# A change to a kernel

A Trainium2 kernel in raw Bass. Each change is traced through the code before it is run; then its result is given, and at the end why.

## The inputs

From the reference program:

~~~python
kernel_name = 'mk_prb_d1_jaxref_r4_bb15a5'
~~~

The reference program's inputs, by name, type and shape:

~~~text
L0_attn_x: float32 [2, 2048, 256]
L0_attn_w_down_q: float32 [128, 256]
L0_attn_w_down_kv: float32 [128, 256]
L0_attn_w_up_q: float32 [1024, 128]
L0_attn_w_up_k: float32 [1024, 128]
L0_attn_w_up_v: float32 [1024, 128]
L0_attn_w_out: float32 [256, 1024]
L0_attn_ln_scale: float32 [256]
L0_attn_ln_bias: float32 [256]
L0_ffn_router_w: float32 [256, 16]
L0_ffn_w_gate_up: float32 [16, 256, 512]
L0_ffn_w_down: float32 [16, 256, 256]
~~~

## The kernel

This version passes the check below. Parts that the changes do not touch are left out, as marked.

~~~python
from contextlib import ExitStack
import concourse.bass as bass
import numpy as np
from concourse import mybir
ALU = mybir.AluOpType
ACT = mybir.ActivationFunctionType
AX = mybir.AxisListType
F32 = mybir.dt.float32
F32R = mybir.dt.float32r
U32 = mybir.dt.uint32
P = 128
B, S, D = 2, 2048, 256
H, DH = 16, 64
E, F = 16, 256
LATENT = 128
TOKENS = B * S
TILES = TOKENS // P
CH = 512
CT = CH // P
KD = D // P
KT = S // P
QC = S // CH
EPS = 1e-5
SCALE = 1.0 / 8.0
PAIRS = B * H // 2
CHOICES = 2
SLOT_TILES = 80
assert SLOT_TILES >= CHOICES * TOKENS // P + E - 1
def need(eng, semaphore, value):
    if isinstance(value, int) and value <= 0:
        return
    eng.wait_ge(semaphore, value)
def within(n, total):
    return not isinstance(n, int) or 0 <= n < total
class Memory:
    def __init__(self, nc, ctx):
        self.nc, self.ctx = nc, ctx
    def sb(self, name, shape, dtype=F32):
        return self.ctx.enter_context(self.nc.sbuf_tensor(name, shape, dtype))
    def bank(self, name):
        return self.ctx.enter_context(self.nc.psum_tensor(name, [P, CH], F32))
    def sem(self, name):
        return self.ctx.enter_context(self.nc.semaphore(name))
def phase_norm(nc, x, wdq, wdkv, wuv, router, ln_scale, ln_bias, identity, iota, earlier, iota_tiles,
               v_scratch, xn_scratch, acc_scratch, slot_rows, cT, slots, weights, tile_expert):
    chunks = TOKENS // CH
    with ExitStack() as ctx:
# ... lines 48 to 73 left out
        ident = m.sb("ident", [P, P])
# ... lines 75 to 128 left out
        def rolled(eng, step):
            for n in range(4):
                step(n // 2, n % 2)
            with eng.Fori(2, chunks // 2) as i:
                for u in range(2):
                    step(i, u)
            step(chunks // 2, 0)
# ... lines 136 to 350 left out
        def _(pe):
            pe.wait_ge(weights_in, 16 * 10)
            def router_logits(n, v):
                need(pe, routed_out, n - 1)
                pe.wait_ge(evac_x, KD * n)
                for j in range(CT):
                    for k in range(KD):
                        mm = nc.tensor.matmul(c_bank[0][:, j * E:(j + 1) * E], xnT_c[v][:, k, j * P:(j + 1) * P],
# ... lines 359 to 366 left out
            def step(i, u):
# ... lines 368 to 374 left out
                if within(n - 1, chunks):
                    need(pe, routed_out, n if last else n - 1)
                    pe.wait_ge(evac_h, KD * n)
                    for c, w in enumerate((wdq_sb, wdkv_sb)):
                        for k in range(KD):
                            mm = nc.tensor.matmul(c_bank[c][:, :], w[:, k, :], hT_c[v][:, k, :], start=(k == 0), stop=(k == KD - 1))
                        mm.then_inc(latent, 1)
                if within(n, chunks):
                    for which, (src, done, evac) in enumerate(((xn[u], norm1, evac_x), (xn2[u], norm2, evac_h))):
                        pe.wait_ge(done, CT * (n + 1))
                        for k in range(KD):
                            need(pe, evac, KD * (n - 1) + k + 1)
                            for j in range(CT):
                                mm = nc.tensor.transpose(t_bank[2 * which + k][:, j * P:(j + 1) * P],
                                                         src[:, j, k * P:(k + 1) * P], ident[:, :])
                            mm.then_inc(turned, 1)
                if within(n - 1, chunks):
# ... lines 392 to 396 left out
                    for j in range(CT):
                        for half in range(2):
                            need(pe, v_out, VN * (n - 1) + 2 * (j - 1) + half + 1)
                            nc.tensor.matmul(v_bank[half][:, :], c_c[v][:, 1, j * P:(j + 1) * P],
                                             wuv_sb[:, half * CH:(half + 1) * CH], start=True, stop=True).then_inc(v_done, 1)
            rolled(pe, step)
def phase_experts(nc, w_gu, w_dn, w_qk, cos_t, sin_t, identity, xn_scratch, slot_rows, y_rows, qk_scratch,
                  cT, slots, tile_expert):
    PER = 16
# ... lines 406 to 408 left out
    with ExitStack() as ctx:
# ... lines 410 to 413 left out
        ident = m.sb("ident2", [P, P])
# ... lines 415 to 437 left out
        w_in = [m.sem(f"w_in{u}") for u in range(2)]
# ... lines 439 to 458 left out
        def rolled(eng, step):
            def turn(i, tiles):
                for j in range(PER):
                    step(PER * i + j, i, j, tiles)
            turn(0, False)
            with eng.Fori(1, FIRST // PER) as i:
                turn(i, False)
            turn(FIRST // PER, True)
            with eng.Fori(FIRST // PER + 1, STEPS // PER - 1) as i:
                turn(i, True)
            turn(STEPS // PER - 1, True)
            for j in range(3):
                step(STEPS + j, STEPS // PER, j, True)
# ... lines 472 to 474 left out
        def _(sp):
            def load_pair(pair, u):
                sp.dma_start(qk_sb[u][:, :, :], w_qk[pair % (H // 2)]).then_inc(w_in[u], 16)
# ... lines 478 to 483 left out
            sp.dma_start(ident[:, :], identity).then_inc(tables_in, 16)
            def step(s, i, j, tiles):
                u = j // 8 % 2
                f = s - FIRST
                if tiles and isinstance(f, int) and f == 0:
                    for n in range(STAGES):
                        sp.wait_ge(scattered[n], 16 * CHOICES * TILES // STAGES)
                    load_rows(0, i, j)
                    load_rows(1, i, j + 1)
                if within(s, STEPS):
                    if j % 8 == 2 and (not isinstance(i, int) or 2 * i + u + 1 < PAIRS):
                        need(sp, pr_done, 16 * (2 * i + u))
                        sp.sem_inc(passed2, 1)
                        load_pair(2 * i + u + 1, 1 - u)
                    at = slice(CH * (j % 4), CH * (j % 4 + 1))
                    sp.wait_ge(hi_done, s + 1)
                    sp.dma_start(qk_scratch[2 * i + u][:, 2 * (j % 8 // 4), at], hi[j % 2][:, :].bitcast(F32)).then_inc(stored[j % 2], 16)
                    sp.wait_ge(lo_done, s + 1)
                    sp.dma_start(qk_scratch[2 * i + u][:, 2 * (j % 8 // 4) + 1, at], lo[j % 2][:, :].bitcast(F32)).then_inc(stored[j % 2], 16)
                if tiles and within(f, SLOT_TILES) and within(f + 2, SLOT_TILES):
                    load_rows(f + 2, i, j)
                if tiles and within(f - 3, SLOT_TILES):
                    sp.wait_ge(y_set, f - 2)
                    sp.dma_start(y_rows.rearrange("(t p) d -> t p d", p=P)[f - 3], y[(j - 3) % 2][:, :]).then_inc(y_kept[(j - 3) % 2], 16)
# ... lines 508 to 512 left out
        def _(pe):
            def step(s, i, j, tiles):
# ... lines 515 to 520 left out
                if within(s, STEPS):
                    if j % 8 == 0:
                        pe.wait_ge(w_in[u], 16 * (i + 1))
# ... lines 524 to 531 left out
                if within(f, SLOT_TILES):
# ... lines 533 to 535 left out
                    for k in range(KD):
                        mm = nc.tensor.transpose(xt_bank[:, P * k:P * (k + 1)], rows[j % 2][:, P * k:P * (k + 1)], ident[:, :])
                    mm.then_inc(xt_done, 1)
                if within(f - 2, SLOT_TILES):
                    pe.wait_ge(gated_set, f - 1)
                    need(pe, gt_set, f - 2)
                    for k in range(F // P):
                        mm = nc.tensor.transpose(gt_bank[:, P * k:P * (k + 1)], gated[j % 2][:, P * k:P * (k + 1)], ident[:, :])
                    mm.then_inc(gt_done, 1)
                if within(f - 1, SLOT_TILES):
# ... lines 546 to 548 left out
                    for k in range(KD):
                        mm = nc.tensor.matmul(gu_bank[(j - 1) % 2][:, :], rowsT[(j - 1) % 2][:, k, :],
                                              gu_sb[:, bass.ds(gu_expert, 1), k, :].rearrange("p e f -> p (e f)"),
                                              start=(k == 0), stop=(k == KD - 1))
                    mm.then_inc(g_done, 1)
                if within(f - 3, SLOT_TILES):
                    pe.wait_ge(gt_set, f - 2)
                    need(pe, y_set, f - 3)
                    for k in range(F // P):
                        mm = nc.tensor.matmul(y_bank[:, 0:D], gatedT[(j - 3) % 2][:, k, :],
                                              dn_sb[:, bass.ds(dn_expert, 1), k, :].rearrange("p e d -> p (e d)"),
                                              start=(k == 0), stop=(k == F // P - 1))
                    mm.then_inc(y_done, 1)
            rolled(pe, step)
        @block.scalar
        def _(act):
            act.wait_ge(tables_in, 48)
            act.wait_ge(w_in[0], 16)
            def step(s, i, j, tiles):
                f = s - FIRST
                if not tiles and (not isinstance(i, int) or i > 0) and j % 2 == 0:
                    e = PER // 2 * (i - 1) + j // 2
                    act.dma_start(gu_sb[:, bass.ds(e, 1), :, :], w_gu[:, bass.ds(e, 1), :, :]).then_inc(experts_in, 16)
                    act.dma_start(dn_sb[:, bass.ds(e, 1), :, :], w_dn[:, bass.ds(e, 1), :, :]).then_inc(experts_in, 16)
                if within(s - 1, STEPS):
# ... lines 574 to 577 left out
                    nc.scalar.activation(hi[v][:, :], rot[v][:, :], ACT.Copy).then_inc(hi_done, 1)
                if tiles and within(f - 2, SLOT_TILES):
                    act.wait_ge(gt_done, f - 1)
                    need(act, y_done, f - 3)
                    nc.scalar.activation(gatedT[j % 2][:, :, :], gt_bank[:, 0:F].rearrange("p (k t) -> p k t", t=P), ACT.Copy).then_inc(gt_set, 1)
# ... lines 583 to 588 left out
        def _(dve):
            dve.wait_ge(tables_in, 48)
            def step(s, i, j, tiles):
                f = s - FIRST
                if within(s, STEPS):
                    need(dve, rot_done, s - 1)
                    at = slice(CH * (j % 4), CH * (j % 4 + 1))
                    for n, (out, table) in enumerate(((by_cos[j % 2], cos_sb), (by_sin[j % 2], sin_sb))):
                        dve.wait_ge(pr_done, 2 * s + n + 1)
                        nc.vector.tensor_tensor(out[:, :], pr_bank[n][:, :], table[:, at], ALU.mult).then_inc(mul_done, 1)
# ... lines 599 to 603 left out
                if tiles and within(f, SLOT_TILES):
                    dve.wait_ge(xt_done, f + 1)
                    need(dve, g_done, f - 1)
                    nc.vector.tensor_copy(rowsT[j % 2][:, :, :], xt_bank[:, 0:D].rearrange("p (k t) -> p k t", t=P)).then_inc(xt_set, 1)
                if within(s, STEPS):
# ... lines 609 to 611 left out
                    nc.vector.tensor_tensor(rot[j % 2][:, :], by_cos[j % 2][:, :], by_sin[j % 2][:, :], ALU.add).then_inc(rot_done, 1)
                if tiles and within(f - 1, SLOT_TILES):
                    dve.wait_ge(silu_done, f)
                    need(dve, gt_done, f - 2)
                    nc.vector.tensor_tensor(gated[(j - 1) % 2][:, :], silu[(j - 1) % 2][:, :], gu_bank[(j - 1) % 2][:, F:2 * F], ALU.mult
                                            ).then_inc(gated_set, 1)
                if tiles and within(f - 3, SLOT_TILES):
                    dve.wait_ge(y_done, f - 2)
                    need(dve, y_kept[(j - 3) % 2], 16 * uses(i, j - 3))
                    nc.vector.tensor_copy(y[(j - 3) % 2][:, :], y_bank[:, 0:D]).then_inc(y_set, 1)
            rolled(dve, step)
        @block.gpsimd
        def _(pool):
            def scatter(n):
                u = n % STAGES
                pool.wait_ge(staged[u], 16 * (n // STAGES + 1))
                for t in range(CT):
                    for choice in range(CHOICES):
                        at = CT * n + t
                        nc.gpsimd.indirect_dma_start(slot_rows, bass.IndirectOffsetOnAxis(ap=slots[:, choice, at:at + 1], axis=0),
                                                     stage[u][:, t, :], None).then_inc(scattered[u], 16)
            for n in range(TILES // CT):
                u = n % STAGES
                if n >= STAGES:
                    pool.wait_ge(scattered[u], 16 * CHOICES * CT * (n // STAGES))
                pool.dma_start(stage[u][:, :, :], xn_scratch[n].rearrange("(j p) d -> p j d", p=P)).then_inc(staged[u], 16)
                if n > 0:
# ... lines 639 to 691 stand in the diff
        rsum_set = m.sem("rsum_set")
        norm_done = m.sem("norm_done")
        op_done = m.sem("op_done")
        acc_done3 = m.sem("acc_done3")
        out_done = m.sem("out_done")
        acc_in = m.sem("acc_in")
        slot_set = m.sem("slot_set")
        fetched = [m.sem(f"fetched{n}") for n in range(CHOICES)]
# ... lines 700 to 767 stand in the diff
            out_t = out.rearrange("(t p) d -> p t d", p=P)
            for n in range(B * QC):
                last = GROUPS // B * (n // QC + 1) - QC + n % QC
                tiles = slice(CT * n, CT * (n + 1))
                sp.wait_ge(acc_done3, 2 * (last + 1))
                sp.wait_ge(mixed, CHOICES * CT * (n + 1))
                sp.dma_start(out_t[:, tiles, :], acc[:, tiles, :]).then_inc(out_done, 16)
# ... lines 775 to 975 stand in the diff
        return nc.dram_tensor(name, shape, F32).ap()
    v_scratch = scratch("v_scratch", (TOKENS // CH, P, H, CT, DH))
    qk_scratch = scratch("qk_scratch", (PAIRS, P, 4, S))
    xn_scratch = scratch("xn_scratch", (TOKENS // CH, CH, D))
    acc_scratch = scratch("acc_scratch", (P, TILES, D))
    slot_rows = scratch("slot_rows", (SLOT_TILES * P, D))
    y_rows = scratch("y_rows", (SLOT_TILES * P, D))
    with ExitStack() as ctx:
        slots = ctx.enter_context(nc.sbuf_tensor("slots", [P, CHOICES, TILES], U32))
        weights = ctx.enter_context(nc.sbuf_tensor("weights", [P, CHOICES, TILES], F32))
        with ExitStack() as inner:
            cT = inner.enter_context(nc.sbuf_tensor("cT", [P, 2, TOKENS], F32))
            tile_expert = inner.enter_context(nc.sbuf_tensor("tile_expert", [1, SLOT_TILES], mybir.dt.int32))
            phase_norm(nc, x, wdq, wdkv, wuv, router, ln_scale, ln_bias, identity, iota, earlier, iota_tiles,
                       v_scratch, xn_scratch, acc_scratch, slot_rows, cT, slots, weights, tile_expert)
            phase_experts(nc, w_gu, w_dn, w_qk, cos_t, sin_t, identity, xn_scratch, slot_rows, y_rows, qk_scratch,
                          cT, slots, tile_expert)
        phase_attention(nc, identity, row_mask, w_out, qk_scratch, v_scratch, acc_scratch, y_rows, slots, weights, out)
def rotary_tables():
    inv_freq = 1.0 / 10000.0 ** (np.arange(0, DH, 2, dtype=np.float32) / DH)
    freqs = np.outer(np.arange(S, dtype=np.float32), inv_freq)
    cos = np.concatenate([np.cos(freqs), np.cos(freqs)], -1)[:, ::2]
    sin = np.concatenate([np.sin(freqs), np.sin(freqs)], -1)[:, ::2]
    c, s = cos.T.astype(np.float32), sin.T.astype(np.float32)
# ... lines 1000 to 1039 left out
~~~

## The check

Each version is built for the chip and then run in the instruction-level simulator with its race detector on. The run must end, and the outputs must be finite and agree with the reference within bounds. A version can fail by a data race, a semaphore race, a deadlock, NaN or inf, wrong values, a read of memory that it has not written, or a refusal by the build. The simulator fills memory that was never written with NaN and refuses most reads of bytes that still belong to an earlier tile.

## Change 1, to the kernel above

~~~diff
--- before.py
+++ after.py
@@ -639,53 +639,64 @@
                     scatter(n - 1)
             scatter(TILES // CT - 1)
 def phase_attention(nc, identity, row_mask, w_out, qk_scratch, v_scratch, acc_scratch, y_rows, slots, weights, out):
-    CHUNKS = PAIRS * 8
-    GROUPS = CHUNKS // 2
-    PER = 16
-    ST = 16
-    KM = DH + CT
-    Q_LOAD, K_LOAD, V_LOAD = 6 * 16, 4 * 16, 10 * 16
+    GROUPS = PAIRS * QC
+    BATCH = 2
+    BATCHES = KT // BATCH
+    PER = 2 * QC * BATCHES
+    TOTAL = GROUPS * BATCHES
+    LEAD = BATCHES + 1
+    RING = 8
+    HALF = KT // 2
+    PAIRS_B = PAIRS // B
     ADDS = (6, 7)
     AFTER = ({0: 1, 1: 1, 3: 2, 4: 3, 5: 4, 6: 5, 7: 6}, {0: 1, 1: 2, 3: 3, 4: 4, 5: 5, 6: 6, 7: 7})
+    K_LOAD, V_LOAD = 16, 16 * QC
     with ExitStack() as ctx:
         m = Memory(nc, ctx)
-        q_hh = [m.sb(f"q_hh{u}", [P, S], F32R) for u in range(2)]
-        q_lm = [m.sb(f"q_lm{u}", [KM, S], F32R) for u in range(2)]
-        k_hl = [[m.sb(f"k_hl{w}{u}", [P, S], F32R) for u in range(2)] for w in range(2)]
-        k_h1 = [[m.sb(f"k_h1{w}{u}", [KM, S], F32R) for u in range(2)] for w in range(2)]
-        v_sb = [[m.sb(f"v_sb{w}{u}", [P, KT, DH]) for u in range(2)] for w in range(2)]
+        q_hl = m.sb("q_hl", [P, 2, S], F32R)
+        k_hl = [m.sb(f"k_hl{w}", [P, 2, S], F32R) for w in range(2)]
+        v_sb = [m.sb(f"v_sb{w}", [P, 2, KT, DH]) for w in range(2)]
         acc = m.sb("acc", [P, TILES, D])
         slot_now = [m.sb(f"slot_now{n}", [P, 1], U32) for n in range(CHOICES)]
         y_in = [m.sb(f"y_in{n}", [P, D]) for n in range(CHOICES)]
-        w_out_sb = m.sb("w_out_sb", [P, H // 2, D])
-        probs = m.sb("probs", [P, 8, CH])
+        w_pair = [m.sb(f"w_pair{w}", [P, D]) for w in range(2)]
+        probs = m.sb("probs", [P, 2 * RING, CH])
         pair_sum = m.sb("pair_sum", [P, 2, CH])
         sums = [m.sb(f"sums{n}", [P, 2, CH]) for n in range(2)]
+        o_raw = [m.sb(f"o_raw{n}", [P, CH]) for n in range(2)]
+        l_turned = m.sb("l_turned", [P, CH // 32, 32])
+        l_inv = m.sb("l_inv", [P, CH // 32])
         rsum = m.sb("rsum", [P, CH])
         normed = [m.sb(f"normed{n}", [P, CH]) for n in range(2)]
-        maxes = [m.sb(f"maxes{n}", [P, CT, 4]) for n in range(2)]
-        neg_max = [m.sb(f"neg_max{n}", [P, KM]) for n in range(2)]
+        maxes = [m.sb(f"maxes{n}", [P, 2, CT, 4]) for n in range(2)]
+        neg_max = m.sb("neg_max", [P, 2, DH])
+        row_max = [m.sb(f"row_max{n}", [P, CH], F32R) for n in range(2)]
         ident = m.sb("ident3", [P, P])
-        mask_sb = m.sb("mask_sb", [KM, CT, P])
-        ones_sb = m.sb("ones_sb", [P, DH])
-        s_bank = [m.bank(f"s_bank{n}") for n in range(2)]
-        a_bank = [m.bank(f"a_bank{n}") for n in range(2)]
-        o_bank = [m.bank(f"o_bank{n}") for n in range(2)]
-        m_bank = [m.bank(f"m_bank{n}") for n in range(2)]
+        mask_sb = m.sb("mask_sb", [P, CT, P])
+        ones_row = m.sb("ones_row", [P, P], F32R)
+        ones_sum = m.sb("ones_sum", [P, DH])
+        def wide(name, banks):
+            return ctx.enter_context(nc.psum_tensor(name, [P, banks, CH], F32))
+        s_bank = [wide(f"s_bank{n}", 2) for n in range(BATCH)]
+        a_bank = wide("a_bank", 2)
+        o_bank = m.bank("o_bank")
+        m_bank = m.bank("m_bank")
         consts_in = m.sem("consts_in")
         consts_set = m.sem("consts_set")
-        blank_set = m.sem("blank_set")
+        mask_clear = m.sem("mask_clear")
         q_in = [m.sem(f"q_in{n}") for n in range(QC)]
         k_in = [m.sem(f"k_in{w}") for w in range(2)]
         v_in = [m.sem(f"v_in{w}") for w in range(2)]
+        w_in = [m.sem(f"w_in3_{w}") for w in range(2)]
         s_done = m.sem("s_done")
         exp_done = m.sem("exp_done")
         a_done = m.sem("a_done")
-        max_done = [m.sem(f"max_done{n}") for n in range(2)]
+        max_done = m.sem("max_done")
         negmax_set = m.sem("negmax_set")
         row_done = m.sem("row_done")
         row_set = m.sem("row_set")
         pv_done = m.sem("pv_done")
+        o_out = m.sem("o_out")
         pair_done = m.sem("pair_done")
         add_done = m.sem("add_done")
         l_done = m.sem("l_done")
@@ -700,68 +711,69 @@
         passed3, passed4 = m.sem("passed3"), m.sem("passed4")
         mixed = m.sem("mixed")
         block = ctx.enter_context(nc.Block())
-        def rolled(eng, chunk):
+        def rolled(eng, batch):
             def turn(i, cs):
                 for c in cs:
-                    chunk(PER * i + c, i, c)
-            turn(-1, (PER - 3, PER - 2, PER - 1))
+                    batch(PER * i + c, i, c)
+            turn(-1, range(PER - LEAD, PER))
             turn(0, range(PER))
-            with eng.Fori(1, CHUNKS // PER - 1) as i:
+            with eng.Fori(1, TOTAL // PER - 1) as i:
                 turn(i, range(PER))
-            turn(CHUNKS // PER - 1, range(PER))
-            turn(CHUNKS // PER, (0, 1))
-        def group(i, c):
-            return PER // 2 * i + c // 2
+            turn(TOTAL // PER - 1, range(PER))
+            turn(TOTAL // PER, range(BATCHES))
         def ahead(i, c, n):
             return i + (c + n) // PER, (c + n) % PER
+        def group(i, c):
+            return 2 * QC * i + c // BATCHES
         def adds(i, c, n):
-            return PER // 2 * sum(ADDS) * i + sum(ADDS) * (c // 2) + ADDS[0] * (c % 2) + AFTER[c % 2][n]
+            half = c * BATCH // HALF
+            return sum(ADDS) * (2 * QC * i + half // 2) + ADDS[0] * (half % 2) + AFTER[half % 2][n]
         @block.sync
         def _(sp):
             def load_q(pair, n):
                 at = slice(CH * n, CH * (n + 1))
-                for u in range(2):
-                    src = qk_scratch[pair][DH * u:DH * (u + 1), :, at]
-                    for dst, kind in ((q_hh[u][0:DH, at], 0), (q_hh[u][DH:P, at], 0), (q_lm[u][0:DH, at], 1)):
-                        sp.dma_start(dst.bitcast(F32), src[:, kind, :]).then_inc(q_in[n], 16)
+                sp.dma_start(q_hl[:, :, at].bitcast(F32), qk_scratch[pair][:, 0:2, at]).then_inc(q_in[n], 16)
             def load_k(pair, w):
-                for u in range(2):
-                    src = qk_scratch[pair][DH * u:DH * (u + 1), :, :]
-                    for half in range(2):
-                        sp.dma_start(k_hl[w][u][DH * half:DH * (half + 1), :].bitcast(F32), src[:, 2 + half, :]).then_inc(k_in[w], 16)
+                sp.dma_start(k_hl[w][:, :, :].bitcast(F32), qk_scratch[pair][:, 2:4, :]).then_inc(k_in[w], 16)
             def load_v(pair, w):
-                b, pair_of_b = pair // (H // 2), pair % (H // 2)
-                for u in range(2):
-                    sp.dma_start(k_h1[w][u][0:DH, :].bitcast(F32), qk_scratch[pair][DH * u:DH * (u + 1), 2, :]).then_inc(v_in[w], 16)
-                    for c in range(QC):
-                        sp.dma_start(v_sb[w][u][:, CT * c:CT * (c + 1), :],
-                                     v_scratch[QC * b + c][:, bass.ds(2 * pair_of_b + u, 1), :, :].rearrange("p h j d -> p (h j) d")
-                                     ).then_inc(v_in[w], 16)
+                b, pair_of_b = pair // PAIRS_B, pair % PAIRS_B
+                for c in range(QC):
+                    sp.dma_start(v_sb[w][:, :, CT * c:CT * (c + 1), :].rearrange("p h j d -> p h (j d)"),
+                                 v_scratch[QC * b + c][:, bass.ds(2 * pair_of_b, 2), :, :].rearrange("p h j d -> p h (j d)")
+                                 ).then_inc(v_in[w], 16)
+            def load_w(pair, w):
+                sp.dma_start(w_pair[w][:, :], w_out.rearrange("(h p) n -> h p n", p=P)[pair % PAIRS_B]).then_inc(w_in[w], 16)
             load_q(0, 0)
             load_k(0, 0)
-            load_q(0, 1)
             sp.dma_start(ident[:, :], identity).then_inc(consts_in, 16)
-            sp.dma_start(mask_sb[DH:KM, :, :], row_mask.rearrange("m (t q) -> m t q", q=P)).then_inc(consts_in, 16)
+            sp.wait_ge(mask_clear, 1)
+            sp.sem_inc(passed4, 1)
+            for u in range(2):
+                sp.dma_start(mask_sb[DH * u:DH * u + CT, :, :], row_mask.rearrange("m (t q) -> m t q", q=P)).then_inc(consts_in, 16)
+            for n in (1, 2, 3):
+                load_q(0, n)
             load_v(0, 0)
-            sp.dma_start(w_out_sb[:, :, :], w_out.rearrange("(h p) n -> p h n", p=P)).then_inc(consts_in, 16)
+            load_w(0, 0)
             sp.dma_start(acc[:, :, :], acc_scratch).then_inc(acc_in, 16)
-            for n in (2, 3):
-                load_q(0, n)
             load_k(1, 1)
             load_v(1, 1)
+            load_w(1, 1)
             def turn(i, last):
                 for w in range(2):
                     if last and w == 1:
                         return
                     for n in range(QC):
-                        sp.wait_ge(s_done, 16 * (PER * i + 8 * w + 2 * n + 2))
+                        sp.wait_ge(s_done, KT * (2 * QC * i + QC * w + n + 1))
                         sp.sem_inc(passed4, 1)
                         load_q(2 * i + w + 1, n)
                     if not last:
-                        sp.wait_ge(pv_done, 8 * (PER * i + 8 * w + 8))
+                        sp.wait_ge(pv_done, KT * (2 * QC * i + QC * w + QC))
                         sp.sem_inc(passed4, 1)
                         load_k(2 * i + w + 2, w)
                         load_v(2 * i + w + 2, w)
+                        sp.wait_ge(op_done, 2 * (2 * QC * i + QC * w + QC))
+                        sp.sem_inc(passed4, 1)
+                        load_w(2 * i + w + 2, w)
             with sp.Fori(0, PAIRS // 2 - 1) as i:
                 turn(i, False)
             turn(PAIRS // 2 - 1, True)
@@ -775,201 +787,240 @@
             sp.wait_ge(out_done, 16 * B * QC)
         @block.tensor
         def _(pe):
-            def scores_T(k, i, c, n):
-                w, u, q = c // 8, n % 2, CH * (c // 2 % QC)
-                tile = 8 * (c % 2) + n // 2
+            def maxima(i, c, j):
+                i, c = ahead(i, c, LEAD)
+                g8, s = c // BATCHES, BATCH * (c % BATCHES) + j
+                w, slot = g8 // QC, g8 % QC
+                q, keys = CH * slot + P * (s // 4), CH * (s % 4)
+                if s == 0 and slot == 0:
+                    pe.wait_ge(k_in[w], K_LOAD * (i + 1))
+                if s == 0:
+                    pe.wait_ge(q_in[slot], 16 * (2 * i + w + 1))
+                need(pe, max_done, BATCH * (PER * i + c) + j)
+                for u in range(2):
+                    head = slice(DH * u, DH * (u + 1))
+                    mm = nc.tensor.matmul(a_bank[:, u, :], q_hl[head, 0, q:q + P], k_hl[w][head, 0, keys:keys + CH],
+                                          start=True, stop=True)
+                mm.then_inc(a_done, 1)
+            def scores(t, i, c, j):
+                g8, tile = c // BATCHES, BATCH * (c % BATCHES) + j
+                w, q = g8 // QC, CH * (g8 % QC)
                 keys = slice(P * tile, P * (tile + 1))
-                if n == 0 and c % 8 == 0:
-                    pe.wait_ge(v_in[w], V_LOAD * (i + 1))
-                if n == 0 and c % 2 == 0:
-                    pe.wait_ge(row_set, k + 2)
-                need(pe, exp_done, 16 * k + n - 1)
-                nc.tensor.matmul(s_bank[n % 2][:, :], k_hl[w][u][:, keys], q_hh[u][:, q:q + CH], start=True, stop=False)
-                nc.tensor.matmul(s_bank[n % 2][:, :], k_h1[w][u][:, keys], q_lm[u][:, q:q + CH], start=False, stop=True
-                                 ).then_inc(s_done, 1)
-            def scores(k, i, c, n):
-                i, c = ahead(i, c, 3)
-                w, u, slot = c // 8, c % 2, c // 2 % QC
-                q = CH * slot + P * (n // 4)
-                if n == 0 and c % 8 == 0:
-                    pe.wait_ge(k_in[w], K_LOAD * (i + 1))
-                if n == 0 and c % 2 == 0:
-                    pe.wait_ge(q_in[slot], Q_LOAD * (2 * i + w + 1))
-                need(pe, max_done[n % 2], 8 * (k + 3) + n // 2)
-                nc.tensor.matmul(a_bank[n % 2][:, :], q_hh[u][:, q:q + P], k_hl[w][u][:, CH * (n % 4):CH * (n % 4 + 1)],
-                                 start=True, stop=True).then_inc(a_done, 1)
-            def values(k, i, c, pair):
-                if pair == 0 and c % 2 == 0:
-                    need(pe, norm_done, group(i, c) - 1)
-                pe.wait_ge(exp_done, 16 * k + 2 * pair + 2)
+                need(pe, exp_done, BATCH * t + j - 1)
+                for k_part, q_part in ((0, 0), (1, 0), (0, 1)):
+                    for u in range(2):
+                        head = slice(DH * u, DH * (u + 1))
+                        nc.tensor.matmul(s_bank[j][:, u, :], k_hl[w][head, k_part, keys], q_hl[head, q_part, q:q + CH],
+                                         start=(k_part == 0 and q_part == 0), stop=False)
+                if tile == 0:
+                    pe.wait_ge(row_set, group(i, c) + 1)
                 for u in range(2):
-                    mm = nc.tensor.matmul(o_bank[c // 2 % 2][DH * u:DH * (u + 1), :], v_sb[c // 8][u][:, 8 * (c % 2) + pair, :],
-                                          probs[:, (2 * pair + u) % 8, :], start=(c % 2 == 0 and pair == 0),
-                                          stop=(c % 2 == 1 and pair == 7))
+                    head = slice(DH * u, DH * (u + 1))
+                    mm = nc.tensor.matmul(s_bank[j][:, u, :], ones_row[head, :], row_max[g8 % 2][head, :], start=False, stop=True)
+                mm.then_inc(s_done, 1)
+            def values(t, i, c, j):
+                g8, tile = c // BATCHES, BATCH * (c % BATCHES) + j
+                w, n = g8 // QC, BATCH * t + j
+                if tile == 0:
+                    need(pe, o_out, group(i, c))
+                    if g8 % QC == 0:
+                        pe.wait_ge(v_in[w], V_LOAD * (i + 1))
+                pe.wait_ge(exp_done, n + 1)
+                for u in range(2):
+                    mm = nc.tensor.matmul(o_bank[DH * u:DH * (u + 1), :], v_sb[w][:, u, tile, :],
+                                          probs[:, 2 * ((BATCH * c + j) % RING) + u, :], start=(tile == 0), stop=(tile == KT - 1))
                 mm.then_inc(pv_done, 1)
-            def output(k, i, c, half):
-                i, c = ahead(i, c, -3)
-                pair = (2 * i + c // 8) % (H // 2)
-                pe.wait_ge(norm_done, group(i, c) + 1)
-                need(pe, row_set, min(k + 3, CHUNKS) if isinstance(k, int) else k + 3)
+            def denominators(g, g8):
+                pe.wait_ge(add_done, sum(ADDS) * g)
+                for u in range(2):
+                    mm = nc.tensor.matmul(m_bank[DH * u:DH * (u + 1), :], ones_sum[:, :], sums[(g8 - 1) % 2][:, u, :],
+                                          start=True, stop=True)
+                mm.then_inc(l_done, 1)
+            def output(g, i, g8, half):
+                i1, w = (i, (g8 - 1) // QC) if g8 > 0 else (i - 1, 1)
+                if half == 0:
+                    if (g8 - 1) % QC == 0:
+                        pe.wait_ge(w_in[w], 16 * (i1 + 1))
+                    pe.wait_ge(norm_done, g)
+                else:
+                    pe.wait_ge(acc_done3, 2 * g - 1)
                 for t in range(2):
-                    tile = slice(P * (2 * half + t), P * (2 * half + t + 1))
-                    mm = nc.tensor.matmul(m_bank[half][:, D * t:D * (t + 1)], normed[c // 2 % 2][:, tile],
-                                          w_out_sb[:, bass.ds(pair, 1), :].rearrange("p h n -> p (h n)"), start=True, stop=True)
+                    for u in range(2):
+                        q = P * (2 * half + t) + DH * u
+                        mm = nc.tensor.matmul(m_bank[DH * u:DH * (u + 1), D * t:D * (t + 1)], normed[(g8 - 1) % 2][:, q:q + DH],
+                                              w_pair[w][:, :], start=True, stop=True)
                 mm.then_inc(op_done, 1)
-            def chunk(k, i, c):
-                g = group(i, c)
-                for pair in range(8):
-                    for n in (2 * pair, 2 * pair + 1):
-                        if within(k, CHUNKS):
-                            scores_T(k, i, c, n)
-                        if within(k + 3, CHUNKS):
-                            scores(k, i, c, n)
-                    if pair < 2 and within(k - 1, CHUNKS):
-                        values(k - 1, *ahead(i, c, -1), pair + 6)
-                    if pair >= 2 and within(k, CHUNKS):
-                        values(k, i, c, pair - 2)
-                    if pair in (3, 4) and c % 2 == 1 and within(g - 1, GROUPS):
-                        output(k, i, c, pair - 3)
-                    if pair == 3 and c % 2 == 0 and within(g - 1, GROUPS):
-                        pe.wait_ge(add_done, sum(ADDS) * g)
-                        need(pe, acc_done3, 2 * (g - 1))
-                        for u in range(2):
-                            mm = nc.tensor.matmul(m_bank[1][DH * u:DH * (u + 1), :], ones_sb[:, :], sums[(c // 2 - 1) % 2][:, u, :],
-                                                  start=True, stop=True)
-                        mm.then_inc(l_done, 1)
-                    if pair == 0 and within(k + 2, CHUNKS):
-                        if isinstance(k, int) and k == -2:
-                            pe.wait_ge(consts_in, 48)
-                            pe.wait_ge(consts_set, 6)
-                            pe.wait_ge(blank_set, 3)
-                        pe.wait_ge(negmax_set, k + 3)
-                        need(pe, row_set, k + 2)
-                        need(pe, acc_done3, 2 * (g - 2) + 1)
-                        nc.tensor.transpose(m_bank[0][0:KM, 0:P], neg_max[c % 2][:, :], ident[:, :]).then_inc(row_done, 1)
-            rolled(pe, chunk)
+            def maxima_rows(g):
+                if isinstance(g, int) and g == -1:
+                    pe.wait_ge(consts_in, 48)
+                    pe.wait_ge(consts_set, 4)
+                pe.wait_ge(negmax_set, g + 2)
+                need(pe, acc_done3, 2 * g)
+                for u in range(2):
+                    mm = nc.tensor.matmul(m_bank[DH * u:DH * (u + 1), 0:P], neg_max[:, u, :], ident[:, :], start=True, stop=True)
+                mm.then_inc(row_done, 1)
+            def batch(t, i, c):
+                g, g8, b = group(i, c), c // BATCHES, c % BATCHES
+                if within(t + LEAD, TOTAL):
+                    maxima(i, c, 0)
+                if within(t, TOTAL):
+                    scores(t, i, c, 0)
+                    scores(t, i, c, 1)
+                if within(t + LEAD, TOTAL):
+                    maxima(i, c, 1)
+                if b == 2 and within(g - 1, GROUPS):
+                    denominators(g, g8)
+                if b in (4, 6) and within(g - 1, GROUPS):
+                    output(g, i, g8, (4, 6).index(b))
+                if b == 7 and within(g + 1, GROUPS):
+                    maxima_rows(g)
+                if within(t, TOTAL):
+                    values(t, i, c, 0)
+                    values(t, i, c, 1)
+            rolled(pe, batch)
         @block.scalar
         def _(act):
-            def chunk(k, i, c):
-                for n in range(ST):
-                    if within(k, CHUNKS):
-                        if n % 2 == 0:
-                            need(act, pv_done, 8 * k + n // 2 - 3)
-                        if n % 2 == 0 and (n >= 8 or not isinstance(k, int) or k > 0):
-                            before, pair = (k, n // 2 - 4) if n >= 8 else (k - 1, n // 2 + 4)
-                            if pair in (2, 3):
-                                act.wait_ge(pair_done, before + 1)
-                            else:
-                                act.wait_ge(add_done, adds(*(ahead(i, c, 0) if n >= 8 else ahead(i, c, -1)), pair))
-                        act.wait_ge(s_done, 16 * k + n + 1)
-                        nc.scalar.activation(probs[:, n % 8, :], s_bank[n % 2][:, :], ACT.Exp, scale=SCALE).then_inc(exp_done, 1)
-            rolled(act, chunk)
+            def batch(t, i, c):
+                g, g8, b = group(i, c), c // BATCHES, c % BATCHES
+                if b == 0 and within(g - 1, GROUPS):
+                    act.wait_ge(pv_done, KT * g)
+                    need(act, norm_done, g - 2)
+                    nc.scalar.activation(o_raw[(g8 - 1) % 2][:, :], o_bank[:, :], ACT.Copy).then_inc(o_out, 1)
+                if not within(t, TOTAL):
+                    return
+                for j in range(BATCH):
+                    n, pair = BATCH * t + j, (BATCH * c + j) % RING
+                    i1, c1 = ahead(i, c, -RING // BATCH)
+                    if within(t - RING // BATCH, TOTAL):
+                        act.wait_ge(pv_done, n - RING + 1)
+                        if pair in (2, 3):
+                            act.wait_ge(pair_done, 2 * 2 * QC * i1 + c1 * BATCH // HALF + 1)
+                        else:
+                            act.wait_ge(add_done, adds(i1, c1, pair))
+                    act.wait_ge(s_done, n + 1)
+                    nc.scalar.activation(probs[:, 2 * pair:2 * pair + 2, :], s_bank[j][:, :, :], ACT.Exp, scale=SCALE
+                                         ).then_inc(exp_done, 1)
+            rolled(act, batch)
         @block.vector
         def _(dve):
-            for n in range(2):
-                nc.vector.memset(neg_max[n][:, :], 0.0).then_inc(blank_set, 1)
-            nc.vector.memset(ones_sb[:, :], 1.0).then_inc(blank_set, 1)
-            dve.wait_ge(blank_set, 3)
-            def add_output(k, i, c, half):
-                g = group(i, c) - 1
+            nc.vector.memset(neg_max[:, :, :], 0.0).then_inc(consts_set, 1)
+            nc.vector.memset(ones_sum[:, :], 1.0).then_inc(consts_set, 1)
+            dve.wait_ge(consts_set, 2)
+            def maxima(i, c, j):
+                i, c = ahead(i, c, LEAD)
+                g8, s = c // BATCHES, BATCH * (c % BATCHES) + j
+                k = BATCH * (PER * i + c) + j
+                dve.wait_ge(a_done, k + 1)
+                nc.vector.tensor_reduce(maxes[g8 % 2][:, :, s // 4, s % 4:s % 4 + 1], a_bank[:, :, :], AX.X, ALU.max
+                                        ).then_inc(max_done, 1)
+                if s == KT - 1:
+                    g = group(i, c)
+                    dve.wait_ge(max_done, KT * (g + 1))
+                    need(dve, row_done, g)
+                    nc.vector.tensor_reduce(neg_max[:, :, 0:CT], maxes[g8 % 2][:, :, :, :], AX.X, ALU.max, negate=True
+                                            ).then_inc(negmax_set, 1)
+            def mix_experts(g, i, g8):
+                choice, tile = g8 % 2, 4 * i + g8 // 2
                 if isinstance(g, int) and g == 0:
                     dve.wait_ge(acc_in, 16)
-                i1, c1 = ahead(i, c, -3)
-                tile = TILES // B * (i1 // (PAIRS // B // 2)) + CT * (c1 // 2 % QC) + 2 * half
+                dve.wait_ge(fetched[choice], 16 * (tile + 1))
+                need(dve, acc_done3, 2 * (g - 1))
+                need(dve, mixed, g)
+                at = acc[:, bass.ds(tile, 1), :].rearrange("p t d -> p (t d)")
+                nc.vector.scalar_tensor_tensor(at, y_in[choice][:, :], weights[:, choice, bass.ds(tile, 1)], at, ALU.mult, ALU.add
+                                               ).then_inc(mixed, 1)
+            def sum_pairs(i, c):
+                half = c * BATCH // HALF
+                n = 2 * 2 * QC * i + half
+                dve.wait_ge(exp_done, HALF * n + 4)
+                if not isinstance(n, int) or n > 0:
+                    i1, c1 = ahead(i, c, -HALF // BATCH)
+                    dve.wait_ge(add_done, adds(i1, c1, 3))
+                nc.vector.tensor_tensor(pair_sum[:, :, :], probs[:, 4:6, :], probs[:, 6:8, :], ALU.add).then_inc(pair_done, 1)
+            def invert(g):
+                dve.wait_ge(l_done, g)
+                need(dve, rsum_set, 3 * (g - 1))
+                nc.vector.transpose(l_turned[:, :, :].rearrange("p b j -> p (b j)"), m_bank[:, :]).then_inc(rsum_set, 1)
+                dve.wait_ge(rsum_set, 3 * g - 2)
+                nc.vector.reciprocal(l_inv[:, :], l_turned[:, :, 0]).then_inc(rsum_set, 1)
+                dve.wait_ge(rsum_set, 3 * g - 1)
+                need(dve, norm_done, g - 1)
+                nc.vector.transpose(rsum[:, :].rearrange("p (b j) -> p b j", j=32),
+                                    l_inv[:, :].unsqueeze(2).broadcast_to([P, CH // 32, 32])).then_inc(rsum_set, 1)
+            def normalise(g, g8):
+                v = (g8 - 1) % 2
+                dve.wait_ge(rsum_set, 3 * g)
+                dve.wait_ge(o_out, g)
+                need(dve, op_done, 2 * (g - 2))
+                nc.vector.tensor_tensor(normed[v][:, :], o_raw[v][:, :], rsum[:, :], ALU.mult).then_inc(norm_done, 1)
+            def add_output(g, i, g8, half):
+                i1, h8 = (i, g8 - 1) if g8 > 0 else (i - 1, 2 * QC - 1)
+                tile = TILES // B * (i1 // (PAIRS_B // 2)) + CT * (h8 % QC) + 2 * half
                 at = acc[:, bass.ds(tile, 2), :]
-                dve.wait_ge(op_done, 2 * g + half + 1)
-                need(dve, acc_done3, 2 * g + half - 7)
-                need(dve, mixed, g + 1)
-                nc.vector.tensor_tensor(at, m_bank[half][:, :].rearrange("p (t n) -> p t n", n=D), at, ALU.add
-                                        ).then_inc(acc_done3, 1)
-            def chunk(k, i, c):
-                g = group(i, c)
-                for n in range(16):
-                    if within(k + 3, CHUNKS):
-                        dve.wait_ge(a_done, 16 * (k + 3) + n + 1)
-                        nc.vector.tensor_reduce(maxes[(c + 1) % 2][:, n // 4, n % 4:n % 4 + 1], a_bank[n % 2][:, :], AX.X, ALU.max
-                                                ).then_inc(max_done[n % 2], 1)
-                    if n == 9 and within(k, CHUNKS):
-                        dve.wait_ge(exp_done, 16 * k + 8)
-                        if not isinstance(k, int) or k > 0:
-                            dve.wait_ge(add_done, adds(*ahead(i, c, -1), 3))
-                        nc.vector.tensor_tensor(pair_sum[:, :, :], probs[:, 4:6, :], probs[:, 6:8, :], ALU.add).then_inc(pair_done, 1)
-                    if n == (3, 5)[c % 2] and within(k + 2, CHUNKS):
-                        if isinstance(k, int) and k == -2:
-                            dve.wait_ge(consts_in, 48)
-                            dve.wait_ge(consts_set, 6)
-                        q = CH * (ahead(i, c, 2)[1] // 2 % QC)
-                        dve.wait_ge(row_done, k + 3)
-                        nc.vector.tensor_tensor(q_lm[c % 2][DH:KM, q:q + CH].rearrange("m (t q) -> m t q", q=P),
-                                                m_bank[0][DH:KM, 0:P].unsqueeze(1).broadcast_to([CT, CT, P]),
-                                                mask_sb[DH:KM, :, :], ALU.mult).then_inc(row_set, 1)
-                    if n in (11, 13) and c % 2 == 1 and within(g - 1, GROUPS):
-                        add_output(k, i, c, (11, 13).index(n))
-                    if n == (11, 1)[c % 2] or n in (13, 15) and c % 2 == 0:
-                        part = 3 if c % 2 else (11, 13, 15).index(n)
-                        if within(g - 1, GROUPS):
-                            dve.wait_ge(l_done, g)
-                            need(dve, norm_done, g - 1)
-                            at = slice(P * part, P * (part + 1))
-                            nc.vector.reciprocal(rsum[:, at], m_bank[1][:, at]).then_inc(rsum_set, 1)
-                    if n == 3 and c % 2 == 1 and within(g - 1, GROUPS):
-                        dve.wait_ge(rsum_set, 4 * g)
-                        dve.wait_ge(pv_done, 16 * g)
-                        need(dve, op_done, 2 * (g - 2))
-                        v = (c // 2 - 1) % 2
-                        nc.vector.tensor_tensor(normed[v][:, :], o_bank[v][:, :], rsum[:, :], ALU.mult).then_inc(norm_done, 1)
-                    if n == 15 and c % 2 == 1 and within(k, CHUNKS):
-                        choice, tile = c // 2 % 2, 4 * i + c // 4
-                        if isinstance(k, int) and k == 1:
-                            dve.wait_ge(acc_in, 16)
-                        dve.wait_ge(fetched[choice], 16 * (tile + 1))
-                        need(dve, acc_done3, 2 * g)
-                        need(dve, mixed, g)
-                        at = acc[:, bass.ds(tile, 1), :].rearrange("p t d -> p (t d)")
-                        nc.vector.scalar_tensor_tensor(at, y_in[choice][:, :], weights[:, choice, bass.ds(tile, 1)], at, ALU.mult, ALU.add
-                                                       ).then_inc(mixed, 1)
-                if within(k + 3, CHUNKS):
-                    for n in range(2):
-                        dve.wait_ge(max_done[n], 8 * (k + 4))
-                    need(dve, row_done, k + 2)
-                    nc.vector.tensor_reduce(neg_max[(c + 1) % 2][:, DH:KM], maxes[(c + 1) % 2][:, :, :], AX.X, ALU.max, negate=True
-                                            ).then_inc(negmax_set, 1)
-            rolled(dve, chunk)
+                dve.wait_ge(op_done, 2 * g - 1 + half)
+                need(dve, acc_done3, 2 * (g - 1) + half - 7)
+                dve.wait_ge(mixed, min(g + 1, GROUPS) if isinstance(g, int) else g + 1)
+                nc.vector.tensor_tensor(at, m_bank[:, :].rearrange("p (t n) -> p t n", n=D), at, ALU.add).then_inc(acc_done3, 1)
+            def spread_rows(g, g8):
+                if isinstance(g, int) and g == -1:
+                    dve.wait_ge(consts_in, 48)
+                dve.wait_ge(row_done, g + 2)
+                nc.vector.tensor_tensor(row_max[(g8 + 1) % 2][:, :].rearrange("p (t q) -> p t q", q=P),
+                                        m_bank[:, 0:P].unsqueeze(1).broadcast_to([P, CT, P]), mask_sb[:, :, :], ALU.mult
+                                        ).then_inc(row_set, 1)
+            def batch(t, i, c):
+                g, g8, b = group(i, c), c // BATCHES, c % BATCHES
+                if within(t + LEAD, TOTAL):
+                    maxima(i, c, 0)
+                    maxima(i, c, 1)
+                if b == 0 and within(g, GROUPS):
+                    mix_experts(g, i, g8)
+                if b in (1, 5) and within(g, GROUPS):
+                    sum_pairs(i, c)
+                if b == 2 and within(g - 1, GROUPS):
+                    invert(g)
+                if b == 3 and within(g - 1, GROUPS):
+                    normalise(g, g8)
+                if b in (4, 6) and within(g - 1, GROUPS):
+                    add_output(g, i, g8, (4, 6).index(b))
+                if b == 7 and within(g + 1, GROUPS):
+                    spread_rows(g, g8)
+            rolled(dve, batch)
         @block.gpsimd
         def _(pool):
-            def chunk(k, i, c):
-                if not within(k, CHUNKS):
+            def batch(t, i, c):
+                if c * BATCH % HALF or not within(t, TOTAL):
                     return
-                g = group(i, c)
-                if c % 2 == 0:
+                g, g8, half = group(i, c), c // BATCHES, c * BATCH // HALF % 2
+                n = 2 * 2 * QC * i + c * BATCH // HALF
+                if half == 0:
                     need(pool, l_done, g - 1)
-                total = sums[c // 2 % 2]
-                for pair in ((1, 3, 4, 5, 6, 7) if c % 2 == 0 else (0, 1, 3, 4, 5, 6, 7)):
+                total = sums[g8 % 2]
+                for pair in ((1, 3, 4, 5, 6, 7) if half == 0 else (0, 1, 3, 4, 5, 6, 7)):
                     if pair == 3:
-                        pool.wait_ge(pair_done, k + 1)
+                        pool.wait_ge(pair_done, n + 1)
                         term = pair_sum[:, :, :]
                     else:
-                        pool.wait_ge(exp_done, 16 * k + 2 * pair + 2)
-                        term = probs[:, 2 * (pair % 4):2 * (pair % 4) + 2, :]
-                    first = c % 2 == 0 and pair == 1
+                        pool.wait_ge(exp_done, HALF * n + pair + 1)
+                        term = probs[:, 2 * pair:2 * pair + 2, :]
+                    first = half == 0 and pair == 1
                     need(pool, add_done, adds(i, c, pair) - 1)
                     nc.gpsimd.tensor_tensor(total[:, :, :], probs[:, 0:2, :] if first else total[:, :, :], term, ALU.add
                                             ).then_inc(add_done, 1)
-                if c % 2 == 0:
-                    n, tile = c // 2 % 2, 4 * i + c // 4
+                if half == 0:
+                    choice, tile = g8 % 2, 4 * i + g8 // 2
                     need(pool, mixed, g - 1)
-                    need(pool, fetched[n], 16 * tile)
-                    nc.gpsimd.tensor_copy(slot_now[n][:, :], slots[:, n, bass.ds(tile, 1)]).then_inc(slot_set, 1)
+                    need(pool, fetched[choice], 16 * tile)
+                    nc.gpsimd.tensor_copy(slot_now[choice][:, :], slots[:, choice, bass.ds(tile, 1)]).then_inc(slot_set, 1)
                     pool.wait_ge(slot_set, g + 1)
                     pool.sem_inc(passed3, 1)
-                    nc.gpsimd.indirect_dma_start(y_in[n][:, :], None, y_rows, bass.IndirectOffsetOnAxis(ap=slot_now[n][:, :], axis=0)
-                                                 ).then_inc(fetched[n], 16)
-            for n in range(2):
-                nc.gpsimd.memset(q_lm[n][DH:KM, :].bitcast(F32), 0.0).then_inc(consts_set, 1)
-                for w in range(2):
-                    nc.gpsimd.memset(k_h1[w][n][DH:KM, :].bitcast(F32), 1.0).then_inc(consts_set, 1)
-            pool.wait_ge(consts_set, 6)
-            rolled(pool, chunk)
+                    nc.gpsimd.indirect_dma_start(y_in[choice][:, :], None, y_rows, bass.IndirectOffsetOnAxis(ap=slot_now[choice][:, :], axis=0)
+                                                 ).then_inc(fetched[choice], 16)
+            nc.gpsimd.memset(mask_sb[:, :, :], 0.0).then_inc(mask_clear, 1)
+            nc.gpsimd.memset(ones_row[:, :].bitcast(F32), 1.0).then_inc(consts_set, 1)
+            nc.gpsimd.memset(sums[0][:, :, :], 0.0).then_inc(consts_set, 1)
+            pool.wait_ge(consts_set, 4)
+            rolled(pool, batch)
 def program(nc, x, wdq, wdkv, w_qk, wuv, w_out, ln_scale, ln_bias, router, w_gu, w_dn,
             identity, iota, earlier, iota_tiles, row_mask, cos_t, sin_t, out):
     def scratch(name, shape):
~~~

### Trace

1. The hunks, in order.
- Constants: GROUPS = 16·4 = 64, BATCHES = 16//2 = 8, PER = 2·4·8 = 64, TOTAL = 512, LEAD = 9, RING = 8, HALF = 8, K_LOAD 16, V_LOAD 64.
- Buffers: `q_hl`, `k_hl`, `v_sb`, `w_pair`, a 16-deep `probs`, `o_raw`, `l_turned`, `l_inv`, `row_max`, `ones_row`, `ones_sum`; two-bank `s_bank[0..1]`, two-bank `a_bank`, one `o_bank`, one `m_bank`.
- Semaphores: `blank_set` goes; `mask_clear`, `w_in`, `o_out` come; `max_done` becomes single.
- `rolled`, `group`, `adds` are re-indexed.
- sync: fewer, larger loads, `load_w`, and the mask after `mask_clear`.
- tensor, scalar, vector, gpsimd: bodies rewritten per batch of two key tiles; start-up memsets moved.

2. Space and banks. PSUM: 2·2 + 2 + 1 + 1 = 8 banks, which is all of them. SBUF per partition: q 16 KiB, k 32, v 16, acc 32, probs 32, sums 8, and about 28 for the rest, so near 164 KiB. Both fit.

3. Loop ends. `turn(-1, range(55, 64))` gives t = -9..-1, so t + 9 starts at 0. `Fori(1, 7)` ends at t = 447, and 447 + 9 = 456 < 512. The last turn gives t = 512..519 with g = 64, so `denominators(64, 0)` and both `output` halves run for group 63. `maxima_rows(-1)` runs at c = 63 and waits `negmax_set` 1, set by the maxima at t = -2. The ranges close.

4. Loads. Could a refill overwrite bytes still being read? `load_q(p+1, n)` waits `s_done` 16·(4p+n+1), and the Trainium skill's TensorE page says matmuls complete in program order, so the earlier maxima on that slot are done too. Slot 0 of pair p+1 is first read at t = 32p+23, in group 4p+2, after group 4p has finished, so there is no cycle. `load_k` and `load_v` wait for the last `pv_done` of pair p. `load_w` waits `op_done` 2·(4p+4), reached at group 4p+4, b = 6, before sync is needed for the next `load_q` wait at the end of that group's scores. These close.

5. Row tiles. In `scores` and `maxima`, u = 0 and u = 1 use partitions 0–63 and 64–127, which are different row tiles. They write `s_bank[j][:, u, :]` and `a_bank[:, u, :]`, different banks for different u, so two row tiles do not share a bank. In `values`, `denominators` and `maxima_rows` the u split is on output partitions, so column tiles share a bank over separate quadrants. The accumulation starts once per bank and ends with the `ones_row` term. This closes.

6. Constants. `consts_in` reaches 16 + 32 = 48, matching its waits; `mask_sb` is cleared before its DMA through `mask_clear`. `consts_set` gets two increments from vector (`neg_max`, `ones_sum`) and two from gpsimd (`ones_row`, `sums[0]`). The waits for 4 need all of them. But `dve.wait_ge(consts_set, 2)` asks for two of four, and gpsimd's two are unordered with vector's two. Different increments can meet this wait, where the removed `blank_set` was vector's alone. It is a possible semaphore race. On likely timing vector's two short memsets meet it first, since gpsimd starts with the larger `mask_sb`, and the values come out the same. This stays open as a candidate.

7. Scalar. At b = 0 of group g the `o_raw` copy waits `pv_done` 16·g, and `values` of group g waits `o_out` ≥ g at tile 0, after the scores of that batch. For t = 0..3 no ring wait is taken, because t − 4 is out of range. At t = 4, n = 8 it waits `pv_done` 1 and `add_done` `adds(0, 0, 0)` = 0 + AFTER[0][0] = 1. So exponentials for tiles 0..7 take no ring wait on gpsimd, and the ring needs gpsimd from tile 8 on.

8. gpsimd, first batch (t = 0, c = 0). g = 0, half = 0, n = 0. The loop runs pairs 1, 3, 4, 5, 6, 7. Pair 1 waits `exp_done` 2 and adds. Pair 3 runs `pool.wait_ge(pair_done, n + 1)`, that is `pair_done` ≥ 1. Only after the whole loop does `if half == 0:` copy `slot_now[0]` and issue the gather that increments `fetched[0]` by 16. Earlier batches return at `not within(t, TOTAL)`, so no gather precedes this one.

9. Vector, first batch (t = 0, c = 0, b = 0). After two maxima it meets `if b == 0 and within(g, GROUPS): mix_experts(g, i, g8)`. With g = 0, choice = 0 and tile = 0, it waits `acc_in` 16 (a load from sync, fine) and then `dve.wait_ge(fetched[choice], 16 * (tile + 1))`, that is `fetched[0]` ≥ 16. The only increment of `pair_done` is in `sum_pairs`, called at `if b in (1, 5)`, so at c = 1, after this wait in vector's program.

10. Is there a way round? Does another instruction raise `fetched[0]` or `pair_done`? `fetched` is raised only by the gather, and `pair_done` only by `sum_pairs`. Could vector reach `sum_pairs` first? Its stream is in order and the wait stands in front; its negative-t batches fail `within(g, GROUPS)` for both calls. Could gpsimd issue the gather before pair 3? The `if half == 0:` block stands after the `for pair` loop in the same stream. So vector waits for gpsimd's gather, and gpsimd waits for vector's `pair_done`. The removed code put the mix at `n == 15 and c % 2 == 1`, after both chunks' `n == 9` pair sums, so the moved call to b = 0 is what makes the cycle. It does not depend on timing.

11. What stops around it. Tensor reaches its next `maxima`, which needs `max_done` from the stalled vector, and halts; scalar then lacks `s_done`; sync waits on `s_done` 16. Nothing breaks the ring.

12. Remaining places, briefly. `invert` reads all of `m_bank` after `l_done` and uses 32×32 block transposes on fp32. Each denominator is repeated over 64 rows, so column 0 of each turned block carries the 32 queries and the second transpose spreads them back. `normalise` waits `rsum_set` 3·g and `o_out` g. `output` half 1 waits `acc_done3` 2g−1 before reusing `m_bank`. `add_output` waits `mixed` g+1, set at b = 0. Their own counts agree.

13. Weighing. Step 6 leaves a start-up wait that two engines' increments can meet, which the race detector may name before group 0. Steps 8 to 10 give a cycle between vector and gpsimd at group 0 that holds on every schedule: `fetched[0]` ≥ 16 against `pair_done` ≥ 1. The certain fault ranks above the possible one, so the forecast is a hang in the attention phase at its first group, with the semaphore race on `consts_set` as second candidate.

Verdict before the run: it deadlocks (chance of passing: 2 in 100).

### Result

The version failed with a semaphore race.

~~~text
SemaphoreRace: DVE (I-19227) waits for semaphore $162 consts_set >= 2, which can be met by Pool (I-21828) (incremented it to 1), DVE (I-19224) (incremented it to 2) and also by DVE (I-19224) (incremented it to 2), DVE (I-19225) (incremented it to 4): on hardware the wait may pass after either.
~~~

## Trying a fix

Step 6 found it: DVE I-19227, `dve.wait_ge(consts_set, 2)`, can be met by Pool I-21828 plus DVE I-19224, or by DVE I-19224 and I-19225. It must count all four. The patch also breaks the cycle of steps 8 to 10 by moving the gather forward.

~~~diff
--- before.py
+++ after.py
@@ -906,5 +906,5 @@
             nc.vector.memset(neg_max[:, :, :], 0.0).then_inc(consts_set, 1)
             nc.vector.memset(ones_sum[:, :], 1.0).then_inc(consts_set, 1)
-            dve.wait_ge(consts_set, 2)
+            dve.wait_ge(consts_set, 4)
             def maxima(i, c, j):
                 i, c = ahead(i, c, LEAD)
@@ -996,4 +996,12 @@
                 if half == 0:
                     need(pool, l_done, g - 1)
+                    choice, tile = g8 % 2, 4 * i + g8 // 2
+                    need(pool, mixed, g - 1)
+                    need(pool, fetched[choice], 16 * tile)
+                    nc.gpsimd.tensor_copy(slot_now[choice][:, :], slots[:, choice, bass.ds(tile, 1)]).then_inc(slot_set, 1)
+                    pool.wait_ge(slot_set, g + 1)
+                    pool.sem_inc(passed3, 1)
+                    nc.gpsimd.indirect_dma_start(y_in[choice][:, :], None, y_rows, bass.IndirectOffsetOnAxis(ap=slot_now[choice][:, :], axis=0)
+                                                 ).then_inc(fetched[choice], 16)
                 total = sums[g8 % 2]
                 for pair in ((1, 3, 4, 5, 6, 7) if half == 0 else (0, 1, 3, 4, 5, 6, 7)):
@@ -1008,13 +1016,4 @@
                     nc.gpsimd.tensor_tensor(total[:, :, :], probs[:, 0:2, :] if first else total[:, :, :], term, ALU.add
                                             ).then_inc(add_done, 1)
-                if half == 0:
-                    choice, tile = g8 % 2, 4 * i + g8 // 2
-                    need(pool, mixed, g - 1)
-                    need(pool, fetched[choice], 16 * tile)
-                    nc.gpsimd.tensor_copy(slot_now[choice][:, :], slots[:, choice, bass.ds(tile, 1)]).then_inc(slot_set, 1)
-                    pool.wait_ge(slot_set, g + 1)
-                    pool.sem_inc(passed3, 1)
-                    nc.gpsimd.indirect_dma_start(y_in[choice][:, :], None, y_rows, bass.IndirectOffsetOnAxis(ap=slot_now[choice][:, :], axis=0)
-                                                 ).then_inc(fetched[choice], 16)
             nc.gpsimd.memset(mask_sb[:, :, :], 0.0).then_inc(mask_clear, 1)
             nc.gpsimd.memset(ones_row[:, :].bitcast(F32), 1.0).then_inc(consts_set, 1)
~~~

A wait for 4 needs all four unconditional memsets, so no subset meets it. The gather of group g now needs only `l_done` g-1, `mixed` g-1 and the earlier adds, all reachable before vector's mix at b = 0, so the cycle opens. The waits guarding `slot_now` and `y_in` move with it. The remaining risk is a later fault in this large rewrite, such as the broadcast transpose or another race; a pass is more likely than not. Chance of passing: 75 in 100.

The patched version failed with a data race.

~~~text
PsumBankConflict: PSUM bank conflict (core 0): PE WRITE(m_bank) and the earlier DVE READ(m_bank) both use PSUM bank 7, partitions 0-31, and nothing orders them: the earlier instruction is DVE instruction #2852 and engine PE is only synchronized with DVE instructions through #2851. Two engines may not access one 2048-byte PSUM bank within the same 32-partition quadrant at the same time, reads included and whether or not their bytes overlap (here partitions 0-127 on DVE and 0-63 on PE): the bank is one single-ported RAM per partition and the hardware does not arbitrate. On trn2 the NEFF runs to completion and NRT reports TRAINIUM_NC_ERROR_TYPE_PSUM_COLLISION (NRT_EXEC_COMPLETED_WITH_ERR, code 1004), a colliding read can return corrupted data and a colliding Activation or DVE write is mostly dropped; measured for every pairing of a PE write, an Activation read or write and a DVE read or write in one block, clean across quadrants and across banks. Order the two with a semaphore wait, or put them on different banks. (neuron-cc's scheduler fences such pairs, in a pass concourse does not ru
~~~

### A second try, on top of the first

The first fault and the deadlock are gone; a third, hidden one shows. PE's write of partitions 0-63 of `m_bank` meets DVE's read #2852, while PE is ordered only through #2851. Up to g = 63, `denominators` follows the `row_set` ≥ g + 1 wait of tile 0, which covers `add_output`. At g = 64 there are no scores, and `maxima_rows(63)` does not run. `denominators(64, 0)` waits only for `add_done`. In group 63 vector has no maxima, so the pair sum of b = 5 comes directly before `add_output(63)` half 1 of b = 6: they fit #2851, reached through `pair_done` and `add_done`, and #2852, whose `acc_done3` 126 nothing on PE awaits. The change dropped the old `need(pe, acc_done3, 2 * (g - 1))` before the denominators. Restoring it supplies the order. The other printed writes of `m_bank` have such a wait.

~~~diff
--- before.py
+++ after.py
@@ -833,4 +833,5 @@
             def denominators(g, g8):
                 pe.wait_ge(add_done, sum(ADDS) * g)
+                need(pe, acc_done3, 2 * (g - 1))
                 for u in range(2):
                     mm = nc.tensor.matmul(m_bank[DH * u:DH * (u + 1), :], ones_sum[:, :], sums[(g8 - 1) % 2][:, u, :],
~~~

At g = 64 the wait asks for `acc_done3` 126, which `add_output(63)` half 1 supplies in the preceding group, so PE's write follows DVE's read. In earlier groups the count is met before b = 2, and at g = 1 it is 0 and skipped, so no cycle arises. The conflict is placed in the last tail, so most of the attention phase has already run cleanly; what remains is the final few steps and the comparison of values. Chance of passing: 88 in 100.

The patched version passed the check.

The run confirms that no listed failure remains; it was not run on a chip. The patches cure the faults. The restored wait is the only line between the second failure and the pass, but the new count and the moved gather of the first try were not tested apart. The first try's "It must count all four" is stricter than the rule: a semaphore raised by Vector alone would also have served that wait. Vector now also waits at start-up for Pool's two memsets, and its mix at b = 0 waits for a gather issued in the same group. The first forecast's "now needs only `l_done` g-1, `mixed` g-1 and the earlier adds" is false: the gather also waits for `fetched[choice]` 16·tile and `slot_set` g + 1.

## Why change 1 failed

A wait for at least a count is sound when each increment that it does not count is ordered after the wait or after the counted ones. Before the change, `blank_set` was raised by Vector alone and `consts_set` by Pool alone, each awaited in full.

The second fault rests on the PSUM page of the Trainium skill: two engines may not use one bank and quadrant at once. The dropped `need` had kept them apart.

The early pass alone looks harmless on a chip. The readers on tensor wait for all four; Vector's next write of `neg_max` waits for `max_done` 16, which is raised by reductions that stand behind the memsets in Vector's own strict FIFO. No chip run was shown.

The trace in hindsight. Step 6 found the exact wait and left it "open as a candidate"; step 13 then ranked it below the cycle. It was assumed that the checker "may" name it. This wait stands in Vector's start-up, before group 0, so it was met long before `mix_experts`. Step 6's guess that Vector's memsets come first was also wrong for this run: the message has Pool at 1.

The cycle of steps 8 to 10 follows from the code, but no run reported it, since the race stopped the version first. The patched version lacks it: the gather stands before the pair loop, while the mix stays at b = 0.

Step 12 is incomplete: "Their own counts agree" misses that `denominators` rewrites `m_bank` with only `add_done` awaited. Scores and `maxima_rows` cover this in the earlier groups, but not in the tail at g = 64. The run of the first try reported a conflict on that bank, and the version with the restored wait passed. The message names no group; that it is the tail is inferred from the code.

To carry over. When start-up memsets on two engines are moved onto one semaphore, each adding 1, check for each wait that every increment it does not count is ordered after the wait or after the counted ones; a partial threshold over such equal increments without that order is a semaphore race and may be reported before a later certain deadlock is reached. When a wait is dropped because other steps of the loop imply it, check the tail, where those steps no longer run.
